# A change to a kernel

A Trainium2 kernel in Tile. Each change is traced through the code before it is run; then its result is given, and at the end why.

## The inputs

The reference program's inputs, by name, type and shape:

~~~text
x: float32 [4, 192, 128, 128]
L0_conv_w_qkv: float32 [768, 192, 1, 1]
L0_conv_w_dw: float32 [768, 1, 3, 3]
L0_conv_w_proj: float32 [192, 192, 1, 1]
L0_conv_w_fc1: float32 [12, 192, 1, 1]
L0_conv_b_fc1: float32 [12]
L0_conv_w_fc2: float32 [192, 12, 1, 1]
L0_conv_b_fc2: float32 [192]
L0_conv_temperature: float32 [8, 1, 1]
L1_conv_pos_w: float32 [192, 1, 3, 3]
L1_conv_pos_b: float32 [192]
L1_conv_qkv_w: float32 [576, 192]
L1_conv_proj_w: float32 [192, 192]
~~~

## The kernel

This version passes the check below. Lines that stand in the diff are not repeated here, as marked.

~~~python
from contextlib import ExitStack
import concourse.bass as bass
import concourse.tile as tile
from concourse import mybir
from concourse._compat import with_exitstack
F32 = mybir.dt.float32
BF16 = mybir.dt.bfloat16
AF = mybir.ActivationFunctionType
ALU = mybir.AluOpType
AX = mybir.AxisListType
B, C, H, W = 4, 192, 128, 128
HEADS0 = 8
CH0 = C // HEADS0
RED = 12
NPX = H * W
HALF = 96
G = 64
NG = 3
RB = 4
NB = H // RB
PX = RB * W
RING = 12
NT = 9
HD1 = 32
NS = NG * NT * 4
GT = NT * 4
QR = 28
def segments(row, n=RB):
    out, done = [], 0
    while done < n:
        slot = (row + done) % RING
        length = min(n - done, RING - slot)
# ... lines 33 to 50 stand in the diff
            nc.vector.scalar_tensor_tensor(
                out[:, o : o + n, :],
                ring[:, slot : slot + n, dx : dx + W],
                w[:, t : t + 1],
                out[:, o : o + n, :],
                ALU.mult,
                ALU.add,
            )
def rows3(t):
    return t.rearrange("p (r w) -> p r w", w=W)
@with_exitstack
def channel_attention_then_dilated_attention(ctx: ExitStack, tc: tile.TileContext, d, out: bass.AP):
# ... lines 63 to 142 stand in the diff
                    if i == NB - 1:
                        nc.vector.tensor_reduce(xrow[:, :, 0:1], xt[:, :, PX - W : PX], AX.X, ALU.add)
                if i == 0:
                    continue
# ... lines 147 to 270 stand in the diff
        rings = ctx.enter_context(tc.tile_pool(name="p2r", bufs=1))
        xp = ctx.enter_context(tc.tile_pool(name="p2x", bufs=3))
        w4 = ctx.enter_context(tc.tile_pool(name="p2a", bufs=4))
        w3 = ctx.enter_context(tc.tile_pool(name="p2b", bufs=3))
        w2 = ctx.enter_context(tc.tile_pool(name="p2c", bufs=2))
        w1 = ctx.enter_context(tc.tile_pool(name="p2d", bufs=1))
# ... lines 277 to 330 stand in the diff
                    mm3(pc, wp, m, xt, stop=False)
                    mm3(pc, mix, m, vs, start=False)
                    nc.scalar.activation(
                        hring[:, m, slot : slot + RB, 1 : W + 1], rows3(pc), AF.Identity, bias=bias[:, m : m + 1]
                    )
                if i == NB - 1:
                    nc.gpsimd.memset(hring[:, :, H % RING, :], 0.0)
            def position(i):
                ys = []
                for g in range(NG):
                    y = w4.tile([128, PX], F32, tag="y", name=f"y{p}_{i}_{g}")
                    dwconv_taps(
                        nc,
                        rows3(y),
                        hring[:, g],
                        posw[:, g, :],
                        i * RB,
                        lambda o, a, g=g: nc.scalar.activation(
                            o, a, AF.Identity, bias=posb[:, g : g + 1], scale=posw[:, g, 4:5]
                        ),
                    )
                    ys.append(y)
                return ys
            def qkv(i, ys):
                slot = i * RB % RING
                q = w2.tile([128, NG, PX], F32, tag="q", name=f"q{p}_{i}")
                qs[i] = q
                for g in range(NG):
                    pad = g + 1
                    for which, ring in ((0, None), (1, kring), (2, vring)):
                        pc = ps_c.tile([128, PX], F32, tag="pc", name=f"pq{p}_{i}_{g}_{which}")
                        mm3(pc, wqkv, which * NG + g, ys)
                        if ring is None:
                            nc.scalar.copy(q[:, g, :], pc)
                            continue
                        rows = ring[:, g, slot : slot + RB, :]
                        nc.scalar.copy(rows[:, :, 3 : 3 + W], rows3(pc))
                        nc.gpsimd.tensor_copy(rows[:, :, 3 - pad : 3], rows[:, :, 3 + pad : 3 : -1])
                        nc.gpsimd.tensor_copy(
                            rows[:, :, 3 + W : 3 + W + pad], rows[:, :, W + 1 : W + 1 - pad : -1]
                        )
                        cols = slice(3 - pad, 3 + W + pad)
                        if i == 0:
                            for r in range(1, pad + 1):
                                nc.gpsimd.tensor_copy(ring[:, g, RING - r, cols], ring[:, g, r, cols])
            def reflect_below():
                for g in range(NG):
                    pad = g + 1
                    cols = slice(3 - pad, 3 + W + pad)
                    for ring in (kring, vring):
                        for r in range(1, pad + 1):
                            nc.gpsimd.tensor_copy(
                                ring[:, g, (H - 1 + r) % RING, cols], ring[:, g, (H - 1 - r) % RING, cols]
                            )
            def windows(ring, i, g, t):
                dil = g + 1
                dy, dx = (t // 3 - 1) * dil, (t % 3 - 1) * dil
                for slot, n, o in segments(i * RB + dy):
                    yield ring[:, g, slot : slot + n, 3 + dx : 3 + dx + W], slice(o * W, (o + n) * W)
            def scores(i):
                q = qs.pop(i)
                sc = ps_s.tile([128, PX], F32, tag="sc", name=f"sc{p}_{i}")
                for n in range(NG * NT):
                    g, t = divmod(n, NT)
                    row, quad = divmod(n, 4)
                    prod = w3.tile([128, PX], F32, tag="prod", name=f"prod{p}_{i}_{n}")
                    for win, px in windows(kring, i, g, t):
                        nc.vector.tensor_mul(rows3(prod[:, px]), rows3(q[:, g, px]), win)
                    nc.tensor.matmul(
                        sc[quad * 32 : (quad + 1) * 32, :],
                        pick[:, QR - 4 * row : QR - 4 * row + 32],
                        prod,
                        start=row == 0,
                        stop=n + 4 >= NG * NT,
                    )
                s_sb = w1.tile([128, PX], F32, tag="s_sb", name=f"s{p}_{i}")
                nc.scalar.copy(s_sb, sc)
                return s_sb
            def softmax(i, s_sb):
                st = ps_s.tile([128, RB, NS], F32, tag="st", name=f"st{p}_{i}")
                for r in range(RB):
                    nc.tensor.matmul(st[:, r, :], s_sb[:, r * W : (r + 1) * W], order, start=True, stop=True)
                nh = RB * NG
                e = w2.tile([128, RB, NS], F32, tag="e", name=f"e{p}_{i}")
                mx = w2.tile([128, nh, 4], F32, tag="mx", name=f"mx{p}_{i}")
                sm = w2.tile([128, nh, 4], F32, tag="sm", name=f"sm{p}_{i}")
                by_tap = lambda a: a.rearrange("p r (g t f) -> p (r g) t f", t=NT, f=4)
                over = lambda a: a.rearrange("p r (g t f) -> p (r g) f t", t=NT, f=4)
                wide = lambda a: a.unsqueeze(2).to_broadcast([128, nh, NT, 4])
                nc.vector.tensor_reduce(mx, over(st), AX.X, ALU.max)
                nc.vector.tensor_sub(by_tap(e), by_tap(st), wide(mx))
                nc.scalar.activation(e, e, AF.Exp, scale=HD1**-0.5)
                nc.vector.reduce_sum(sm, over(e), axis=AX.X)
                nc.vector.reciprocal(sm, sm)
                nc.vector.tensor_mul(by_tap(e), by_tap(e), wide(sm))
                parts = w2.tile([128, RB, NG, 3, GT], BF16, tag="parts", name=f"parts{p}_{i}")
                part = lambda s: parts[:, :, :, s, :].rearrange("p r g c -> p (r g) c")
                whole = e.rearrange("p r (g c) -> p (r g) c", c=GT)
                nc.scalar.copy(part(0), whole)
                nc.vector.tensor_sub(whole, whole, part(0))
                nc.scalar.copy(part(1), whole)
                nc.vector.tensor_sub(part(2), whole, part(1))
                return parts
            def weights(i, parts):
                tr = []
                for g in range(NG):
                    pe = ps_s.tile([128, PX], BF16, tag="pe", name=f"pe{p}_{i}_{g}")
                    for r in range(RB):
                        nc.tensor.transpose(
                            pe[:NS, r * W : (r + 1) * W], parts[:, r, g].rearrange("p s c -> p (s c)"), ident16
                        )
                    e_sb = w1.tile([NS, PX], BF16, tag=f"e_sb{g}", name=f"e_sb{p}_{i}_{g}")
                    nc.scalar.copy(e_sb, pe[:NS, :])
                    tr.append(e_sb)
                return tr
            def mixed(i, e_sb):
                accs = []
                for g in range(NG):
                    acc = w4.tile([128, PX], F32, tag="acc", name=f"acc{p}_{i}_{g}")
                    for t in range(NT):
                        n = g * NT + t
                        ex = ps_e.tile([128, PX], F32, tag="ex", name=f"ex{p}_{i}_{n}")
                        nc.tensor.matmul(ex, spread[:, t, :], e_sb[g], start=True, stop=True)
                        term = acc
                        if t:
                            term = w3.tile([128, PX], F32, tag="term", name=f"term{p}_{i}_{n}")
                        for win, px in windows(vring, i, g, t):
                            nc.vector.tensor_mul(rows3(term[:, px]), rows3(ex[:, px]), win)
                        if t:
                            nc.gpsimd.tensor_add(acc, acc, term)
                    accs.append(acc)
                for m in range(NG):
                    pc = ps_c.tile([128, PX], F32, tag="pc", name=f"po{p}_{i}_{m}")
                    mm3(pc, wo, m, accs)
                    o = w3.tile([128, PX], F32, tag="o", name=f"o{p}_{i}_{m}")
                    nc.scalar.copy(o, pc)
                    for im in range(2):
                        nc.sync.dma_start(
                            out[2 * p + im, m * G : (m + 1) * G, i * RB : (i + 1) * RB, :].rearrange(
                                "c h w -> c (h w)"
# ... lines 471 to 480 stand in the diff
                    s_sb = scores(a)
                    e = softmax(a, s_sb)
                if 0 <= i - 1 < NB:
                    layer0(i - 1)
                if a >= 0:
                    e_sb = weights(a, e)
                ys = position(i - 2) if 0 <= i - 2 < NB else None
                if a >= 0:
                    mixed(a, e_sb)
                if ys is not None:
                    qkv(i - 2, ys)
# ... lines 492 to 498 stand in the diff
    order = np.zeros((128, NS), f)
    for col in range(NS):
        order[col // 4 % 4 * 32 + col // 16 * 4 + col % 4, col] = 1
    spread = np.zeros((3, NT, 4, NT, 4, HD1), f)
    for t in range(NT):
        for h in range(4):
            spread[:, t, h, t, h] = 1
# ... lines 506 to 513 stand in the diff
        "spread": spread.reshape(NS, NT, 128).astype(bf),
        "ident16": np.eye(128, dtype=f).astype(bf),
    }
def _laid_out(inputs):
    import numpy as np
    a = {k: np.asarray(v) for k, v in inputs.items()}
    wq = a["L0_conv_w_qkv"][:, :, 0, 0]
    dw = a["L0_conv_w_dw"][:, 0].reshape(4 * C, NT)
    wproj = a["L0_conv_w_proj"][:, :, 0, 0]
    w1 = a["L1_conv_qkv_w"]
    def halves(w):
        return w.reshape(2, HALF, -1).transpose(1, 0, 2)
    def twice(w):
        g = w.reshape(NG, G, -1).transpose(1, 0, 2)
        return np.concatenate([g, g])
    def pair(w):
        m = w.shape[0] // G
        t = w.reshape(m, G, NG, G).transpose(3, 2, 0, 1)
        z = np.zeros((2, G, NG, m, 2, G), w.dtype)
# ... lines 533 to 552 stand in the diff
        "wqkv": pair(w1),
        "wo": pair(a["L1_conv_proj_w"]),
        **_shapes_only(),
    }
    return {k: np.ascontiguousarray(v) for k, v in out.items()}
def build(arrays):
    import concourse.bacc as bacc
    nc = bacc.Bacc("TRN2", target_bir_lowering=False, num_devices=1)
    d = {
        n: nc.dram_tensor(f"in_{n}", a.shape, mybir.dt.from_np(a.dtype), kind="ExternalInput").ap()
        for n, a in arrays.items()
    }
    out = nc.dram_tensor("out_0", (B, C, H, W), F32, kind="ExternalOutput").ap()
    with tile.TileContext(nc) as tc:
        channel_attention_then_dilated_attention(tc, d, out)
    return nc
def kernel(**inputs):
    from concourse.bass_utils import run_bass_kernel_spmd
    arrays = _laid_out(inputs)
    nc = build(arrays)
    r = run_bass_kernel_spmd(nc, [{f"in_{n}": v for n, v in arrays.items()}], core_ids=[0])
    return r.results[0]["out_0"]
~~~

## The check

Each version is built for the chip and then run in the instruction-level simulator with its race detector on. The run must end, and the outputs must be finite and agree with the reference within bounds. A version can fail by a data race, a semaphore race, a deadlock, NaN or inf, wrong values, a read of memory that it has not written, or a refusal by the build. The simulator fills memory that was never written with NaN and refuses most reads of bytes that still belong to an earlier tile. Tile gives a tile its slot at its first write; tiles of one tag take their slots in the order in which the code first writes them, while other ready work may be reordered; a deadlock over slots is found when the kernel is built.

## Change 1, to the kernel above

~~~diff
--- before.py
+++ after.py
@@ -33,18 +33,11 @@
         out.append((slot, length, done))
         done += length
     return out
-def dwconv_taps(nc, out, ring, w, row, start, side=None):
+def dwconv_taps(nc, out, ring, w, row, start):
     slot = row % RING
     start(out, ring[:, slot : slot + RB, 1 : W + 1])
-    done = [4]
-    if side is not None:
-        for t in (3, 5):
-            term = rows3(side())
-            nc.scalar.activation(term, ring[:, slot : slot + RB, t - 3 : t - 3 + W], AF.Copy, scale=w[:, t : t + 1])
-            nc.gpsimd.tensor_add(out, out, term)
-            done.append(t)
     for t in range(NT):
-        if t in done:
+        if t == 4:
             continue
         dy, dx = t // 3 - 1, t % 3
         for slot, n, o in segments(row + dy):
@@ -63,80 +56,100 @@
     nc = tc.nc
     x = d["x"]
     const = ctx.enter_context(tc.tile_pool(name="const", bufs=1))
-    dram = ctx.enter_context(tc.tile_pool(name="dram", bufs=2, space=bass.MemoryType.DRAM))
+    dram = ctx.enter_context(tc.tile_pool(name="dram", bufs=1, space=bass.MemoryType.DRAM))
     def load(pool, name):
         t = pool.tile(list(d[name].shape), d[name].dtype, tag=name, name=name)
         nc.sync.dma_start(t, d[name])
         return t
-    ident = load(const, "ident")
     mixes, biases = [], []
     for p in range(B // 2):
         mix = const.tile([128, NG, NG, 128], F32, tag=f"mix{p}", name=f"mix{p}")
         nc.gpsimd.memset(mix, 0.0)
         mixes.append(mix)
         biases.append(const.tile([128, NG], F32, tag=f"bias{p}", name=f"bias{p}"))
-    first_pass(tc, d, x, load, dram, ident, mixes, biases)
-    second_pass(tc, d, x, load, ident, mixes, biases, out)
-def first_pass(tc, d, x, load, dram, ident, mixes, biases):
+    qk_dram = dram.tile([B, 2 * C, H, W], F32, tag="qk_dram", name="qk_dram")
+    v_dram = dram.tile([B, C, H, W], F32, tag="v_dram", name="v_dram")
+    mix_dram = dram.tile([B, C, C], F32, tag="mix_dram", name="mix_dram")
+    project(tc, d, x, load, qk_dram, v_dram, biases)
+    channel_attention(tc, d, load, qk_dram, mix_dram, mixes)
+    second_pass(tc, d, x, load, mixes, biases, v_dram, out)
+def project(tc, d, x, load, qk_dram, v_dram, biases):
     nc = tc.nc
     with ExitStack() as ctx:
         wts = ctx.enter_context(tc.tile_pool(name="p1w", bufs=1))
         rings = ctx.enter_context(tc.tile_pool(name="p1r", bufs=1))
         xs_p = ctx.enter_context(tc.tile_pool(name="p1x", bufs=4))
-        qk_p = ctx.enter_context(tc.tile_pool(name="p1q", bufs=6))
-        tr_p = ctx.enter_context(tc.tile_pool(name="p1t", bufs=6))
+        u_p = ctx.enter_context(tc.tile_pool(name="p1u", bufs=4))
+        v_p = ctx.enter_context(tc.tile_pool(name="p1v", bufs=6))
         junk_p = ctx.enter_context(tc.tile_pool(name="p1j", bufs=2))
-        side_p = ctx.enter_context(tc.tile_pool(name="p1z", bufs=6))
         st = ctx.enter_context(tc.tile_pool(name="p1s", bufs=2))
-        ps_u = ctx.enter_context(tc.tile_pool(name="p1pu", bufs=3, space=bass.MemoryType.PSUM))
-        ps_t = ctx.enter_context(tc.tile_pool(name="p1pt", bufs=3, space=bass.MemoryType.PSUM))
+        ps_u = ctx.enter_context(tc.tile_pool(name="p1pu", bufs=6, space=bass.MemoryType.PSUM))
         ps_g = ctx.enter_context(tc.tile_pool(name="p1pg", bufs=2, space=bass.MemoryType.PSUM))
-        wqk, dwqk = load(wts, "wqk"), load(wts, "dwqk")
-        wl, dwl = load(wts, "wl"), load(wts, "dwl")
-        wprojT, wprojI = load(wts, "wprojT"), load(wts, "eye")
+        wx, wx2, dwv = load(wts, "wx"), load(wts, "wx2"), load(wts, "dwv")
+        wl, wl2, dwl = load(wts, "wl"), load(wts, "wl2"), load(wts, "dwl")
+        wprojI, wprojT = load(wts, "eye"), load(wts, "wprojT")
         fc1T, bfc1, fc2T, bfc2 = (load(wts, n) for n in ("fc1T", "bfc1", "fc2T", "bfc2"))
-        tempr, mask = load(wts, "tempr"), load(wts, "mask")
         nc.vector.tensor_add(wprojI, wprojI, wprojT)
         ring = rings.tile([128, 3, RING, W + 2], F32, tag="ring", name="ring")
         nc.gpsimd.memset(ring, 0.0)
-        attn = rings.tile([HALF, 2, C], F32, tag="attn", name="attn")
-        nc.gpsimd.memset(attn, 0.0)
-        def first_tap(mt):
-            def start(o, i):
-                nc.scalar.activation(o, i, AF.Copy, scale=dwqk[:, mt, 4:5])
-            return start
-        def side():
-            return side_p.tile([128, PX], F32, tag="side", name="side")
-        for b in range(B):
-            gram = st.tile([HALF, 2, HALF], F32, tag="gram", name=f"gram{b}")
-            ssq = st.tile([128, 3, NB], F32, tag="ssq", name=f"ssq{b}")
-            xsum = st.tile([HALF, 2, NB], F32, tag="xsum", name=f"xsum{b}")
-            xcol = st.tile([HALF, 2, 2, H], F32, tag="xcol", name=f"xcol{b}")
-            xrow = st.tile([HALF, 2, 3], F32, tag="xrow", name=f"xrow{b}")
-            nc.gpsimd.memset(gram, 0.0)
+        for p in range(B // 2):
+            im0 = 2 * p
+            xsum = st.tile([128, 3, NB], F32, tag="xsum", name=f"xsum{p}")
+            xcol = st.tile([128, 3, 2, H], F32, tag="xcol", name=f"xcol{p}")
+            xrow = st.tile([128, 3, 3], F32, tag="xrow", name=f"xrow{p}")
             nc.gpsimd.memset(xrow, 0.0)
-            if b:
+            if p:
                 nc.gpsimd.memset(ring[:, :, RING - 1, :], 0.0)
             for i in range(NB + 1):
                 if i < NB:
-                    xt = xs_p.tile([HALF, 2, PX], F32, tag="xt", name=f"xt{b}_{i}")
+                    rows = slice(i * RB, (i + 1) * RB)
+                    xt = xs_p.tile([128, 3, PX], F32, tag="xt", name=f"xt{p}_{i}")
                     nc.sync.dma_start(
-                        xt, x[b, :, i * RB : (i + 1) * RB, :].rearrange("(s p) h w -> p s (h w)", p=HALF)
-                    )
+                        xt[:, 0:2, :], x[im0 : im0 + 2, 0:128, rows, :].rearrange("b c h w -> c b (h w)")
+                    )
+                    for im in range(2):
+                        nc.sync.dma_start(
+                            xt[im * G : (im + 1) * G, 2, :], x[im0 + im, 128:C, rows, :].rearrange("c h w -> c (h w)")
+                        )
                     slot = i * RB % RING
+                    us = [u_p.tile([128, 3, PX], F32, tag="us", name=f"us{p}_{i}_{im}") for im in range(2)]
                     for mt in range(3):
-                        pu = ps_u.tile([128, PX], F32, tag="pu", name=f"pu{b}_{i}_{mt}")
-                        for s in range(2):
-                            nc.tensor.matmul(
-                                pu, wqk[:, s, mt * 128 : (mt + 1) * 128], xt[:, s, :], start=s == 0, stop=s == 1
-                            )
-                        nc.scalar.copy(ring[:, mt, slot : slot + RB, 1 : W + 1], rows3(pu))
-                    for s in range(2):
-                        junk = junk_p.tile([128, PX], F32, tag="junk", name=f"jx{b}_{i}_{s}")
-                        nc.scalar.activation(junk[:HALF], xt[:, s, :], AF.Copy, accum_out=xsum[:, s, i : i + 1])
+                        cols = slice(mt * 128, (mt + 1) * 128)
+                        pus = [ps_u.tile([128, PX], F32, tag="pu", name=f"pu{p}_{i}_{mt}_{im}") for im in range(2)]
+                        for im in range(2):
+                            nc.tensor.matmul(pus[im], wx[:, cols], xt[:, im, :], start=True, stop=False)
+                        for im in range(2):
+                            half = slice(im * G, (im + 1) * G)
+                            nc.tensor.matmul(pus[im], wx2[half, cols], xt[half, 2, :], start=False, stop=True)
+                        for im in range(2):
+                            nc.scalar.copy(us[im][:, mt, :], pus[im])
+                    for im in range(2):
+                        nc.sync.dma_start(
+                            qk_dram[im0 + im, :, rows, :].rearrange("(m c) h w -> c m (h w)", c=128), us[im]
+                        )
+                    pus = [ps_u.tile([128, PX], F32, tag="pu", name=f"pv{p}_{i}_{im}") for im in range(3)]
+                    for im in range(2):
+                        nc.tensor.matmul(pus[im], wx[:, 2 * C : 2 * C + 128], xt[:, im, :], start=True, stop=False)
+                    for im in range(2):
+                        half = slice(im * G, (im + 1) * G)
+                        nc.tensor.matmul(
+                            pus[im], wx2[half, 2 * C : 2 * C + 128], xt[half, 2, :], start=False, stop=True
+                        )
+                    for im in range(2):
+                        half = slice(im * G, (im + 1) * G)
+                        nc.tensor.matmul(pus[2][half], wx[:, 2 * C + 128 :], xt[:, im, :], start=True, stop=False)
+                    for im in range(2):
+                        half = slice(im * G, (im + 1) * G)
+                        nc.tensor.matmul(
+                            pus[2][half], wx2[half, 2 * C + 128 :], xt[half, 2, :], start=False, stop=True
+                        )
+                    for k in range(3):
+                        nc.scalar.copy(ring[:, k, slot : slot + RB, 1 : W + 1], rows3(pus[k]))
+                    for k in range(3):
+                        junk = junk_p.tile([128, PX], F32, tag="junk", name=f"jx{p}_{i}_{k}")
+                        nc.scalar.activation(junk, xt[:, k, :], AF.Copy, accum_out=xsum[:, k, i : i + 1])
                         nc.gpsimd.tensor_copy(
-                            xcol[:, s, :, i * RB : (i + 1) * RB].rearrange("p c r -> p r c"),
-                            rows3(xt[:, s, :])[:, :, 0 : W : W - 1],
+                            xcol[:, k, :, rows].rearrange("p c r -> p r c"), rows3(xt[:, k, :])[:, :, 0 : W : W - 1]
                         )
                     if i == 0:
                         nc.vector.tensor_reduce(xrow[:, :, 2:3], xt[:, :, 0:W], AX.X, ALU.add)
@@ -147,124 +160,193 @@
                 j = i - 1
                 if i == NB:
                     nc.gpsimd.memset(ring[:, :, H % RING, :], 0.0)
-                qks = []
-                for mt in range(3):
-                    qk = qk_p.tile([128, PX], F32, tag="qk", name=f"qk{b}_{j}_{mt}")
-                    dwconv_taps(nc, rows3(qk), ring[:, mt], dwqk[:, mt, :], j * RB, first_tap(mt), side)
-                    junk = junk_p.tile([128, PX], F32, tag="junk", name=f"jq{b}_{j}_{mt}")
-                    nc.scalar.activation(junk, qk, AF.Square, accum_out=ssq[:, mt, j : j + 1])
-                    qks.append(qk)
-                pg = ps_g.tile([HALF, 2, HALF], F32, tag="pg", name=f"pg{b}_{j}")
-                qkTs = []
-                for r in range(RB):
-                    pt = ps_t.tile([128, 3, 128], F32, tag="pt", name=f"pt{b}_{j}_{r}")
-                    for mt in range(3):
-                        nc.tensor.transpose(pt[:, mt, :], qks[mt][:, r * W : (r + 1) * W], ident)
-                    qkT = tr_p.tile([128, 2 * C], F32, tag="qkT", name=f"qkT{b}_{j}_{r}")
-                    nc.scalar.copy(qkT, pt.rearrange("p m c -> p (m c)"))
-                    qkTs.append(qkT)
-                for s in range(2):
-                    for r in range(RB):
-                        nc.tensor.matmul(
-                            pg[:, s, :],
-                            qkTs[r][:, s * HALF : (s + 1) * HALF],
-                            qkTs[r][:, C + s * HALF : C + (s + 1) * HALF],
-                            start=r == 0,
-                            stop=r == RB - 1,
-                        )
-                nc.vector.tensor_add(gram, gram, pg)
-            small = lambda shape, name: st.tile(shape, F32, tag=name, name=f"{name}{b}")
+                vts = v_p.tile([128, 3, PX], F32, tag="vts", bufs=3, name=f"v{p}_{j}")
+                for k in range(3):
+                    dwconv_taps(
+                        nc,
+                        rows3(vts[:, k, :]),
+                        ring[:, k],
+                        dwv[:, k, :],
+                        j * RB,
+                        lambda o, a, k=k: nc.scalar.activation(o, a, AF.Copy, scale=dwv[:, k, 4:5]),
+                    )
+                rows = slice(j * RB, (j + 1) * RB)
+                nc.sync.dma_start(
+                    v_dram[im0 : im0 + 2, 0:128, rows, :].rearrange("b c h w -> c b (h w)"), vts[:, 0:2, :]
+                )
+                for im in range(2):
+                    nc.sync.dma_start(
+                        v_dram[im0 + im, 128:C, rows, :].rearrange("c h w -> c (h w)"), vts[im * G : (im + 1) * G, 2, :]
+                    )
+            gate_bias(nc, st, ps_g, p, xsum, xcol, xrow, wl, wl2, dwl, fc1T, bfc1, fc2T, bfc2, wprojI, biases[p])
+def gate_bias(nc, st, ps_g, p, xsum, xcol, xrow, wl, wl2, dwl, fc1T, bfc1, fc2T, bfc2, wprojI, bias):
+    small = lambda shape, name: st.tile(shape, F32, tag=name, name=f"{name}{p}")
+    tot = small([128, 3], "tot")
+    nc.vector.reduce_sum(tot, xsum, axis=AX.X)
+    col = small([128, 3, 2], "col")
+    nc.vector.reduce_sum(col, xcol, axis=AX.X)
+    reach = small([128, 3, 3, 3], "reach")
+    cut = small([128, 3, 3, 2], "cut")
+    nc.vector.tensor_sub(reach[:, :, :, 1], tot.unsqueeze(2).to_broadcast([128, 3, 3]), xrow)
+    for e, c in enumerate((1, 0)):
+        nc.vector.tensor_copy(cut[:, :, :, e], col[:, :, c : c + 1].to_broadcast([128, 3, 3]))
+        nc.vector.tensor_sub(cut[:, :, 0, e], cut[:, :, 0, e], xcol[:, :, c, H - 1])
+        nc.vector.tensor_sub(cut[:, :, 2, e], cut[:, :, 2, e], xcol[:, :, c, 0])
+        nc.vector.tensor_sub(reach[:, :, :, 2 * e], reach[:, :, :, 1], cut[:, :, :, e])
+    taps = lambda a: a.rearrange("p y x -> p (y x)")
+    pl = ps_g.tile([HALF, 2, 2, NT], F32, tag="pg", name=f"pl{p}")
+    for m in range(2):
+        cols = slice(m * HALF, (m + 1) * HALF)
+        for im in range(2):
+            half = slice(im * G, (im + 1) * G)
+            nc.tensor.matmul(pl[:, m, im, :], wl[:, cols], taps(reach[:, im]), start=True, stop=False)
+            nc.tensor.matmul(pl[:, m, im, :], wl2[half, cols], taps(reach[half, 2]), start=False, stop=True)
+    lt = small([HALF, 2, 2, NT], "lt")
+    nc.vector.tensor_mul(lt, pl, dwl.unsqueeze(2).to_broadcast([HALF, 2, 2, NT]))
+    pool = small([HALF, 2, 2], "pool")
+    nc.vector.reduce_sum(pool, lt, axis=AX.X)
+    nc.vector.tensor_scalar_mul(pool, pool, 1.0 / NPX)
+    pf = ps_g.tile([RED, 2], F32, tag="pg", name=f"pf{p}")
+    for s in range(2):
+        nc.tensor.matmul(pf, fc1T[:, s, :], pool[:, s, :], start=s == 0, stop=s == 1)
+    hid = small([RED, 2], "hid")
+    nc.vector.tensor_scalar(hid, pf, bfc1, 0.0, ALU.add, ALU.max)
+    pf2 = ps_g.tile([HALF, 2, 2], F32, tag="pg", name=f"pf2{p}")
+    for m in range(2):
+        nc.tensor.matmul(pf2[:, m, :], fc2T[:, m * HALF : (m + 1) * HALF], hid, start=True, stop=True)
+    gate, sig = small([HALF, 2, 2], "gate"), small([HALF, 2, 2], "sig")
+    nc.vector.tensor_add(gate, pf2, bfc2.unsqueeze(2).to_broadcast([HALF, 2, 2]))
+    nc.scalar.activation(sig, gate, AF.Sigmoid)
+    nc.vector.tensor_mul(gate, gate, sig)
+    pb = ps_g.tile([128, NG], F32, tag="pg", name=f"pb{p}")
+    for im in range(2):
+        for m in range(NG):
+            for s in range(2):
+                nc.tensor.matmul(
+                    pb[im * G : (im + 1) * G, m : m + 1],
+                    wprojI[:, s, m * G : (m + 1) * G],
+                    gate[:, s, im : im + 1],
+                    start=s == 0,
+                    stop=s == 1,
+                )
+    nc.vector.tensor_copy(bias, pb)
+def channel_attention(tc, d, load, qk_dram, mix_dram, mixes):
+    nc = tc.nc
+    with ExitStack() as ctx:
+        wts = ctx.enter_context(tc.tile_pool(name="paw", bufs=1))
+        band_p = ctx.enter_context(tc.tile_pool(name="pab", bufs=3))
+        u_p = ctx.enter_context(tc.tile_pool(name="pau", bufs=3))
+        q_p = ctx.enter_context(tc.tile_pool(name="paq", bufs=2))
+        k_p = ctx.enter_context(tc.tile_pool(name="pak", bufs=1))
+        st = ctx.enter_context(tc.tile_pool(name="pas", bufs=2))
+        fin = ctx.enter_context(tc.tile_pool(name="paf", bufs=1))
+        ps_c = ctx.enter_context(tc.tile_pool(name="papc", bufs=4, space=bass.MemoryType.PSUM))
+        ps_g = ctx.enter_context(tc.tile_pool(name="papg", bufs=2, space=bass.MemoryType.PSUM))
+        ps_s = ctx.enter_context(tc.tile_pool(name="paps", bufs=2, space=bass.MemoryType.PSUM))
+        same, fold, ones = load(wts, "same"), load(wts, "fold"), load(wts, "ones")
+        wph, tempr = load(wts, "wph"), load(wts, "temp")
+        logits = fin.tile([CH0, B, HEADS0, CH0], F32, tag="logits", name="logits")
+        nq = fin.tile([CH0, B, HEADS0], F32, tag="nq", name="nq")
+        nk = fin.tile([CH0, B, HEADS0, CH0], F32, tag="nk", name="nk")
+        def convolved(hd, which, pool):
+            c0 = which * C + hd * CH0
+            full = pool.tile([128, CH0, B, W], F32, tag="conv", name=f"conv{which}_{hd}")
+            stats = st.tile([128, B, CH0, 6], F32, tag=f"stats{which}", name=f"stats{which}_{hd}")
+            for c4 in range(0, CH0, 4):
+                band = band_p.tile([128, 4, 3, 128], F32, tag="band", name=f"band{which}_{hd}_{c4}")
+                nc.sync.dma_start(band, d["bands"][:, c0 + c4 : c0 + c4 + 4])
+                u = u_p.tile([128, 4, B, W], F32, tag="u", name=f"u{which}_{hd}_{c4}")
+                for b in range(B):
+                    nc.sync.dma_start(
+                        u[:, :, b, :], qk_dram[b, c0 + c4 : c0 + c4 + 4].rearrange("c h w -> h c w")
+                    )
+                for c in range(4):
+                    pc = ps_c.tile([128, B, W], F32, tag="pc", name=f"pc{which}_{hd}_{c4}_{c}")
+                    nc.tensor.matmul(pc, band[:, c, 1, :], u[:, c], start=True, stop=False)
+                    nc.tensor.matmul(
+                        pc[:, :, 1:W], band[:, c, 0, :], u[:, c, :, 0 : W - 1], start=False, stop=False
+                    )
+                    nc.tensor.matmul(
+                        pc[:, :, 0 : W - 1], band[:, c, 2, :], u[:, c, :, 1:W], start=False, stop=True
+                    )
+                    nc.scalar.copy(full[:, c4 + c], pc)
+                    for b in range(B):
+                        nc.vector.bn_stats(stats[:, b, c4 + c, :], full[:, c4 + c, b, :])
+            flat = stats.rearrange("p b c s -> p (b c) s")
+            sq = st.tile([128, B, CH0], F32, tag=f"sq{which}", name=f"sq{which}_{hd}")
+            sqf = sq.rearrange("p b c -> p (b c)")
+            nc.vector.tensor_mul(flat[:, :, 1:5:3], flat[:, :, 1:5:3], flat[:, :, 1:5:3])
+            nc.vector.tensor_add(sqf, flat[:, :, 1], flat[:, :, 4])
+            nc.vector.tensor_scalar_mul(sqf, sqf, float(W // 2))
+            nc.vector.tensor_add(sqf, sqf, flat[:, :, 2])
+            nc.vector.tensor_add(sqf, sqf, flat[:, :, 5])
+            return full, sq
+        def products(hd, q, sq, k, sk):
+            gram = ps_g.tile([HALF, B, HALF], F32, tag="gram", name=f"gram{hd}")
+            for b in range(B):
+                for w in range(0, W, 4):
+                    nc.tensor.matmul(
+                        gram[:, b, :], q[:, :, b, w : w + 4], k[:, :, b, w : w + 4], start=w == 0, stop=w + 4 == W
+                    )
+            kept = st.tile([HALF, B * CH0, 4], F32, tag="kept", name=f"kept{hd}")
+            nc.vector.tensor_mul(
+                kept,
+                gram.rearrange("p b (c w) -> p (b c) w", w=4),
+                same.unsqueeze(1).to_broadcast([HALF, B * CH0, 4]),
+            )
+            part = st.tile([HALF, B * CH0], F32, tag="part", name=f"part{hd}")
+            nc.vector.reduce_sum(part, kept, axis=AX.X)
+            sm = ps_s.tile([CH0, 2 * B * CH0 + B], F32, tag="sm", name=f"sm{hd}")
+            nc.tensor.matmul(sm[:, : B * CH0], fold, part, start=True, stop=True)
+            nc.tensor.matmul(
+                sm[:, B * CH0 : 2 * B * CH0], ones[:, :CH0], sk.rearrange("p b c -> p (b c)"), start=True, stop=True
+            )
+            for b in range(B):
+                nc.tensor.matmul(
+                    sm[:, 2 * B * CH0 + b : 2 * B * CH0 + b + 1], sq[:, b, :], ones[:, :1], start=True, stop=True
+                )
+            by_image = lambda a: a.rearrange("p (b c) -> p b c", b=B)
+            nc.vector.tensor_copy(logits[:, :, hd, :], by_image(sm[:, : B * CH0]))
+            nc.vector.tensor_copy(nk[:, :, hd, :], by_image(sm[:, B * CH0 : 2 * B * CH0]))
+            nc.vector.tensor_copy(nq[:, :, hd], sm[:, 2 * B * CH0 :])
+        for hd in range(HEADS0):
+            q, sq = convolved(hd, 0, q_p)
+            k, sk = convolved(hd, 1, k_p)
+            products(hd, q, sq, k, sk)
+        for n in (nq, nk):
+            flat = n.rearrange("p b h -> p (b h)") if n is nq else n.rearrange("p b h c -> p (b h c)")
+            nc.scalar.activation(flat, flat, AF.Sqrt)
+            nc.vector.tensor_scalar_max(flat, flat, 1e-12)
+            nc.vector.reciprocal(flat, flat)
+        nc.vector.tensor_mul(nq, nq, tempr.unsqueeze(1).to_broadcast([CH0, B, HEADS0]))
+        nh = B * HEADS0
+        rows = logits.rearrange("p b h c -> p (b h) c")
+        wide = lambda a: a.unsqueeze(2).to_broadcast([CH0, nh, CH0])
+        nc.vector.tensor_mul(rows, rows, nk.rearrange("p b h c -> p (b h) c"))
+        nc.vector.tensor_mul(rows, rows, wide(nq.rearrange("p b h -> p (b h)")))
+        top, tot = fin.tile([CH0, nh], F32, tag="top", name="top"), fin.tile([CH0, nh], F32, tag="tot", name="tot")
+        nc.vector.tensor_reduce(top, rows, AX.X, ALU.max)
+        nc.vector.tensor_sub(rows, rows, wide(top))
+        nc.scalar.activation(rows, rows, AF.Exp)
+        nc.vector.reduce_sum(tot, rows, axis=AX.X)
+        nc.vector.reciprocal(tot, tot)
+        nc.vector.tensor_mul(rows, rows, wide(tot))
+        for b in range(B):
+            mixed = fin.tile([CH0, HEADS0, C], F32, tag="mixed", bufs=2, name=f"mixed{b}")
+            for hd in range(0, HEADS0, 2):
+                pm = ps_c.tile([128, B, W], F32, tag="pc", name=f"pm{b}_{hd}")
+                two = pm.rearrange("p b w -> p (b w)")[:CH0, : 2 * C].rearrange("p (h o) -> p h o", h=2)
+                for e in range(2):
+                    nc.tensor.matmul(two[:, e, :], logits[:, b, hd + e, :], wph[:, hd + e, :], start=True, stop=True)
+                nc.vector.tensor_copy(mixed[:, hd : hd + 2, :], two)
+            nc.sync.dma_start(mix_dram[b].rearrange("(h c) o -> c h o", c=CH0), mixed)
             p0 = (b % 2) * G
-            mix, bias = mixes[b // 2], biases[b // 2]
-            rn = small([128, 3], "rn")
-            nc.vector.reduce_sum(rn, ssq, axis=AX.X)
-            nc.scalar.activation(rn, rn, AF.Sqrt)
-            nc.vector.tensor_scalar_max(rn, rn, 1e-12)
-            nc.vector.reciprocal(rn, rn)
-            rnd = dram.tile([2 * C], F32, tag="rnd", name=f"rnd{b}")
-            nc.sync.dma_start(rnd.rearrange("(m p) -> p m", p=128), rn)
-            rq = small([HALF, 2], "rq")
-            rk = small([HALF, C], "rk")
-            nc.sync.dma_start(rq, rnd[0:C].rearrange("(s p) -> p s", p=HALF))
-            nc.sync.dma_start(rk, rnd[C : 2 * C].unsqueeze(0).to_broadcast([HALF, C]))
-            nc.vector.tensor_mul(rq, rq, tempr)
-            for s in range(2):
-                a = small([HALF, HALF], "a")
-                nc.vector.scalar_tensor_tensor(
-                    a, gram[:, s, :], rq[:, s : s + 1], rk[:, s * HALF : (s + 1) * HALF], ALU.mult, ALU.mult
+            for k in range(NG):
+                nc.sync.dma_start(
+                    mixes[b // 2][p0 : p0 + G, k, :, p0 : p0 + G],
+                    mix_dram[b, k * G : (k + 1) * G, :].rearrange("c (m o) -> c m o", o=G),
                 )
-                nc.vector.tensor_add(a, a, mask)
-                nm, sm = small([HALF, 1], "nm"), small([HALF, 1], "sm")
-                nc.vector.tensor_reduce(nm, a, AX.X, ALU.max, negate=True)
-                nc.scalar.activation(a, a, AF.Exp, bias=nm, accum_out=sm)
-                nc.vector.reciprocal(sm, sm)
-                nc.vector.tensor_scalar_mul(attn[:, s, s * HALF : (s + 1) * HALF], a, sm)
-            for k in range(NG):
-                pm = ps_u.tile([128, PX], F32, tag="pu", name=f"pm{b}_{k}")
-                for s in range(2):
-                    nc.tensor.matmul(
-                        pm[p0 : p0 + G, :C],
-                        attn[:, s, k * G : (k + 1) * G],
-                        wprojT[:, s, :],
-                        start=s == 0,
-                        stop=s == 1,
-                    )
-                nc.vector.tensor_copy(
-                    mix[p0 : p0 + G, k, :, p0 : p0 + G], pm[p0 : p0 + G, :C].rearrange("p (m o) -> p m o", o=G)
-                )
-            tot = small([HALF, 2], "tot")
-            nc.vector.reduce_sum(tot, xsum, axis=AX.X)
-            col = small([HALF, 2, 2], "col")
-            nc.vector.reduce_sum(col, xcol, axis=AX.X)
-            reach = small([HALF, 2, 3, 3], "reach")
-            cut = small([HALF, 2, 3, 2], "cut")
-            nc.vector.tensor_sub(reach[:, :, :, 1], tot.unsqueeze(2).to_broadcast([HALF, 2, 3]), xrow)
-            for e, c in enumerate((1, 0)):
-                nc.vector.tensor_copy(cut[:, :, :, e], col[:, :, c : c + 1].to_broadcast([HALF, 2, 3]))
-                nc.vector.tensor_sub(cut[:, :, 0, e], cut[:, :, 0, e], xcol[:, :, c, H - 1])
-                nc.vector.tensor_sub(cut[:, :, 2, e], cut[:, :, 2, e], xcol[:, :, c, 0])
-                nc.vector.tensor_sub(reach[:, :, :, 2 * e], reach[:, :, :, 1], cut[:, :, :, e])
-            pool = small([HALF, 2], "pool")
-            pl = ps_g.tile([HALF, 2, HALF], F32, tag="pg", name=f"pl{b}")
-            for m in range(2):
-                for s in range(2):
-                    nc.tensor.matmul(
-                        pl[:, m, :NT],
-                        wl[:, s, m * HALF : (m + 1) * HALF],
-                        reach[:, s].rearrange("p y x -> p (y x)"),
-                        start=s == 0,
-                        stop=s == 1,
-                    )
-            lt = small([HALF, 2, NT], "lt")
-            nc.vector.tensor_mul(lt, pl[:, :, :NT], dwl)
-            nc.vector.reduce_sum(pool, lt, axis=AX.X)
-            nc.vector.tensor_scalar_mul(pool, pool, 1.0 / NPX)
-            pf = ps_g.tile([HALF, 2, HALF], F32, tag="pg", name=f"pf{b}")
-            for s in range(2):
-                nc.tensor.matmul(pf[:RED, 0, 0:1], fc1T[:, s, :], pool[:, s : s + 1], start=s == 0, stop=s == 1)
-            hid = small([RED, 1], "hid")
-            nc.vector.tensor_scalar(hid, pf[:RED, 0, 0:1], bfc1, 0.0, ALU.add, ALU.max)
-            pf2 = ps_g.tile([HALF, 2, HALF], F32, tag="pg", name=f"pf2{b}")
-            for m in range(2):
-                nc.tensor.matmul(
-                    pf2[:, m, 0:1], fc2T[:, m * HALF : (m + 1) * HALF], hid, start=True, stop=True
-                )
-            gate, sig = small([HALF, 2], "gate"), small([HALF, 2], "sig")
-            nc.vector.tensor_add(gate, pf2[:, :, 0], bfc2)
-            nc.scalar.activation(sig, gate, AF.Sigmoid)
-            nc.vector.tensor_mul(gate, gate, sig)
-            pb = ps_t.tile([128, 3, 128], F32, tag="pt", name=f"pb{b}")
-            for m in range(NG):
-                for s in range(2):
-                    nc.tensor.matmul(
-                        pb[p0 : p0 + G, m, 0:1],
-                        wprojI[:, s, m * G : (m + 1) * G],
-                        gate[:, s : s + 1],
-                        start=s == 0,
-                        stop=s == 1,
-                    )
-            nc.vector.tensor_copy(bias[p0 : p0 + G, :], pb[p0 : p0 + G, :, 0])
-def second_pass(tc, d, x, load, ident, mixes, biases, out):
+def second_pass(tc, d, x, load, mixes, biases, v_dram, out):
     nc = tc.nc
     with ExitStack() as ctx:
         wts = ctx.enter_context(tc.tile_pool(name="p2w", bufs=1))
@@ -277,54 +359,32 @@
         ps_c = ctx.enter_context(tc.tile_pool(name="p2pc", bufs=2, space=bass.MemoryType.PSUM))
         ps_e = ctx.enter_context(tc.tile_pool(name="p2pe", bufs=3, space=bass.MemoryType.PSUM))
         ps_s = ctx.enter_context(tc.tile_pool(name="p2ps", bufs=1, space=bass.MemoryType.PSUM))
-        wv, wp, wqkv, wo = (load(wts, n) for n in ("wv", "wp", "wqkv", "wo"))
-        dwv, posw, posb = (load(wts, n) for n in ("dwv", "posw", "posb"))
+        wp, wqkv, wo = (load(wts, n) for n in ("wp", "wqkv", "wo"))
+        posw, posb = (load(wts, n) for n in ("posw", "posb"))
         pick, order, spread, ident16 = (load(wts, n) for n in ("pick", "order", "spread", "ident16"))
         nc.vector.tensor_scalar_add(posw[:, :, 4], posw[:, :, 4], 1.0)
-        uring = rings.tile([128, NG, RING, W + 2], F32, tag="uring", name="uring")
         hring = rings.tile([128, NG, RING, W + 2], F32, tag="hring", name="hring")
         kring = rings.tile([128, NG, RING, W + 6], F32, tag="kring", name="kring")
         vring = rings.tile([128, NG, RING, W + 6], F32, tag="vring", name="vring")
-        nc.gpsimd.memset(uring, 0.0)
         nc.gpsimd.memset(hring, 0.0)
         def mm3(ps, w, m, rhs, start=True, stop=True):
             for k in range(NG):
                 nc.tensor.matmul(ps, w[:, k, m, :], rhs[k], start=start and k == 0, stop=stop and k == NG - 1)
         for p in range(B // 2):
             mix, bias = mixes[p], biases[p]
-            xts, qs = {}, {}
+            qs = {}
             if p:
-                nc.gpsimd.memset(uring[:, :, RING - 1, :], 0.0)
                 nc.gpsimd.memset(hring[:, :, RING - 1, :], 0.0)
-            def conv_v(i):
+            def layer0(i):
                 xt = xp.tile([128, NG, PX], F32, tag="xt", name=f"x{p}_{i}")
-                for im in range(2):
-                    nc.sync.dma_start(
-                        xt[im * G : (im + 1) * G],
-                        x[2 * p + im, :, i * RB : (i + 1) * RB, :].rearrange("(g c) h w -> c g (h w)", c=G),
-                    )
-                xts[i] = [xt[:, k, :] for k in range(NG)]
-                slot = i * RB % RING
-                for m in range(NG):
-                    pc = ps_c.tile([128, PX], F32, tag="pc", name=f"pu{p}_{i}_{m}")
-                    mm3(pc, wv, m, xts[i])
-                    nc.scalar.copy(uring[:, m, slot : slot + RB, 1 : W + 1], rows3(pc))
-                if i == NB - 1:
-                    nc.gpsimd.memset(uring[:, :, H % RING, :], 0.0)
-            def layer0(i):
-                vs = []
-                for g in range(NG):
-                    v = w3.tile([128, PX], F32, tag="v", name=f"v{p}_{i}_{g}")
-                    dwconv_taps(
-                        nc,
-                        rows3(v),
-                        uring[:, g],
-                        dwv[:, g, :],
-                        i * RB,
-                        lambda o, a, g=g: nc.scalar.activation(o, a, AF.Copy, scale=dwv[:, g, 4:5]),
-                    )
-                    vs.append(v)
-                xt = xts.pop(i)
+                vt = xp.tile([128, NG, PX], F32, tag="vt", name=f"v{p}_{i}")
+                for t, of in ((xt, x), (vt, v_dram)):
+                    for im in range(2):
+                        nc.sync.dma_start(
+                            t[im * G : (im + 1) * G],
+                            of[2 * p + im, :, i * RB : (i + 1) * RB, :].rearrange("(g c) h w -> c g (h w)", c=G),
+                        )
+                xt, vs = ([t[:, k, :] for k in range(NG)] for t in (xt, vt))
                 slot = i * RB % RING
                 for m in range(NG):
                     pc = ps_c.tile([128, PX], F32, tag="pc", name=f"ph{p}_{i}_{m}")
@@ -471,10 +531,8 @@
                             ),
                             o[im * G : (im + 1) * G, :],
                         )
-            for i in range(NB + 4):
+            for i in range(1, NB + 4):
                 a = i - 4
-                if i < NB:
-                    conv_v(i)
                 if a == NB - 1:
                     reflect_below()
                 if a >= 0:
@@ -492,7 +550,6 @@
 def _shapes_only():
     import numpy as np
     f = np.float32
-    head = np.arange(HALF) // CH0
     eye = np.eye(C, dtype=f).reshape(2, HALF, C).transpose(1, 0, 2)
     pick = np.zeros((128, QR + 32), f)
     pick[np.arange(128), QR + np.arange(128) // HD1] = 1
@@ -506,8 +563,9 @@
     import ml_dtypes
     bf = ml_dtypes.bfloat16
     return {
-        "ident": np.eye(128, dtype=f),
-        "mask": np.where(head[:, None] == head[None, :], 0.0, -1e30).astype(f),
+        "same": np.tile(np.eye(4, dtype=f), (CH0, 1)),
+        "fold": np.repeat(np.eye(CH0, dtype=f), 4, axis=0),
+        "ones": np.ones((128, CH0), f),
         "eye": eye,
         "pick": pick,
         "order": order,
@@ -533,20 +591,32 @@
         z[0, :, :, :, 0] = t
         z[1, :, :, :, 1] = t
         return z.reshape(128, NG, m, 128)
+    def rest(w):
+        return np.concatenate([w[128:], w[128:]])
+    def by_tile(w):
+        return np.stack([w[:128], w[:128], rest(w)], axis=1)
+    bands = np.zeros((H, 2 * C, 3, H), dw.dtype)
+    taps = dw[: 2 * C].reshape(2 * C, 3, 3)
+    for dy in range(3):
+        o = np.arange(max(0, 1 - dy), min(H, H + 1 - dy))
+        bands[o + dy - 1, :, :, o] = taps[:, dy, :]
+    wx = wq[: 3 * C].T
     out = {
         "x": a["x"],
-        "wqk": halves(wq[: 2 * C].T),
-        "dwqk": dw[: 2 * C].reshape(3, 128, NT).transpose(1, 0, 2),
-        "wl": halves(wq[3 * C :].T),
+        "wx": wx[:128],
+        "wx2": rest(wx),
+        "bands": bands,
+        "wl": wq[3 * C :].T[:128],
+        "wl2": rest(wq[3 * C :].T),
         "dwl": halves(dw[3 * C :]),
         "wprojT": halves(wproj.T),
         "fc1T": halves(a["L0_conv_w_fc1"][:, :, 0, 0].T),
         "bfc1": a["L0_conv_b_fc1"].reshape(RED, 1),
         "fc2T": a["L0_conv_w_fc2"][:, :, 0, 0].T,
         "bfc2": a["L0_conv_b_fc2"].reshape(2, HALF).T,
-        "tempr": np.repeat(a["L0_conv_temperature"].reshape(-1), CH0).reshape(2, HALF).T,
-        "wv": pair(wq[2 * C : 3 * C]),
-        "dwv": twice(dw[2 * C : 3 * C]),
+        "temp": np.broadcast_to(a["L0_conv_temperature"].reshape(1, HEADS0), (CH0, HEADS0)),
+        "wph": wproj.T.reshape(HEADS0, CH0, C).transpose(1, 0, 2),
+        "dwv": by_tile(dw[2 * C : 3 * C]),
         "wp": pair(wproj),
         "posw": twice(a["L1_conv_pos_w"].reshape(C, NT)),
         "posb": twice(a["L1_conv_pos_b"].reshape(C, 1))[:, :, 0],
~~~

### Trace

1. The diff, hunk by hunk.
- `dwconv_taps` loses `side`; tap 4 comes from `start` and eight taps run on VectorE.
- The driver drops `ident` and adds DRAM tiles `qk_dram`, `v_dram`, `mix_dram`. `first_pass` becomes `project` and `channel_attention`.
- `project` works on image pairs: pools p1w to p1s, `ps_u` bufs=6, `ps_g` bufs=2, tags `xt`, `us`, `vts`, `pu`, `pg`.
- `gate_bias` holds the pooled branch for two images on 128 partitions.
- `channel_attention` adds pools paw, pab, pau, paq, pak, pas, paf and PSUM papc 4, papg 2, paps 2.
- `second_pass` loses `uring`, `wv`, `dwv` and `conv_v`. `layer0` loads `xt` and `vt`, and the loop starts at 1.
- The host arrays are re-laid: `bands`, `wx`, `wx2`, `wl2`, `wph`, `temp`, `same`, `fold`, `ones`.

2. `dwconv_taps`: after `start`, t runs over 0..8 except 4. All remaining callers pass six arguments and no `side`, `position` included. The work matches what the old code did without `side`.

3. `project`, PSUM use. `pus` are [128, 512] fp32, one bank each. 6 + 2 banks make 8, which fits. Per band, each mt writes two `pu` tiles and the v part three. Each is copied by ScalarE before its slot returns. In the v part, `pus[0..2]` are all first written by matmuls before any copy, needing three of six slots.

4. `pus[2][half]`: im=0 writes partitions 0-63 and im=1 writes 64-127. The starts therefore clear quadrants 0-1 and then 2-3, and neither clears the other. The closing matmuls use rows 0-63 and rows 64-127, which are different row tiles in one bank. Could they conflict? The Trainium skill quotes that different row tiles may not access one bank at the same time, while its measured collision was in one bank × quadrant. Here the quadrants differ, so this stays a possible hazard that the printed lines do not settle.

5. Space in `project`, per partition: `ring` 3·12·130·4 = 18720, `xt` 4·6144 = 24576, `us` 4·6144 = 24576, `vts` 3·6144 = 18432, junk 4096, weights near 10 KB, statistics near 8 KB, const near 9 KB. This comes to about 118 KB, far below the limit.

6. Pooled branch: `xt[:, 0:2]` holds channels 0-127 of both images and `xt[half, 2]` channels 128-191 of image im. The pair `wl[:, cols]` with `reach[:, im]` and `wl2[half, cols]` with `reach[half, 2]` covers all 192 channels. Each group in `pl` closes before the next start, so clearing bits loses no sum. `bias` is written on 64-partition halves of `pb`, then copied whole. Values agree.

7. `channel_attention`, convolution. `bands[o+dy-1, :, :, o]` puts input row o+dy-1 against output row o. The middle matmul with start=True covers all 512 columns, and the other two add to 4 × 127 column subsets whose bits are set. Column w receives u[w-1] by tap dx=0 and u[w+1] by dx=2, so the arithmetic is right.

8. PSUM there: `pc` 4·128·4 = 2048 B, `gram` 4·96·4 = 1536 B, `sm` (192+4)·4 = 784 B. Each fits one bank, and 4+2+2 = 8 banks.

9. SBUF there, per partition. Does it fit? Each tag reserves its bufs times its largest tile:
- `conv` is [128, 24, 4, 128] fp32: 12288·4 = 49152 B. `q_p` bufs=2 gives 98304, `k_p` bufs=1 gives 49152, together 147456.
- `band` is 4·3·128·4 = 6144, times 3 = 18432. Running total 165888.
- `u` is 4·4·128·4 = 8192, times 3 = 24576. Running total 190464.
- `stats0`, `stats1`: 4·24·6·4 = 2304, two tags, two bufs = 9216. Running total 199680.
- `sq0`, `sq1`: 384·4 = 1536. `kept`: 1536·2 = 3072. `part`: 384·2 = 768. Running total 205056.
- `logits` 3072, `nk` 3072, `nq` 128, `top` and `tot` 256. Running total 211584.
- `mixed` 8·192·4 = 6144, bufs=2, 12288. Running total 223872.
- paw: `wph` 8·192·4 = 6144, `same` 16, `fold` 96, `ones` 96, `temp` 32 = 6384. Running total 230256.
- const stays open: two `mix` of 3·3·128·4 = 4608 give 9216, two biases 24. Total 239496 B.
The Trainium skill's SBUF page gives 224 KiB = 229376 B active, and about 208 KiB = 212992 B after the descriptor scratch. The total is over both, by 26504 B against the usable figure, before padding.

10. Is the count mistaken somewhere? `project`'s pools are closed by its `ExitStack`, and none of them is counted above. Reserving fewer partitions saves nothing, since the allocator takes the bytes on all 128. Could reuse by lifetime help? Taking away the late `mixed`, `top` and `tot` leaves 226952 B, still over 212992. Those remaining tags all belong to pools held open across the head loop. As a measure of the method, the old `second_pass` sums as follows: rings 76032, `xt` 18432, w4 16384, w3 24576, w2 near 21.7 KB, w1 5120, weights near 31 KB, const near 9.8 KB. That is about 203 KB, which fits under 212992, consistent with it having passed.

11. Remaining places. `second_pass` loses `uring` 18720, `wv` 4608 and `v` 6144 and gains `vt` 18432, so it shrinks. In `layer0`, channel g·64+c goes to partition im·64+c, matching `pair`. The loop from i=1 reaches `layer0(0)` first and `layer0(31)` at i=32, so no band is lost. `mix_dram` is written as "(h c) o" and read by k·64 channels, and its `mixes` blocks sit on a zeroed tile; Tile tracks both dependencies.

12. Weighing. The row-tile pair in `pus[2]` is only possible, and would be met at run time. The space excess in `channel_attention` is fixed by printed shapes and buffer counts, holds on every schedule, and is met while building. The forecast is that the build refuses the kernel for lack of SBUF space.

Verdict before the run: the build refuses it (chance of passing: 5 in 100).

### Result

The version was refused by the build.

~~~text
AssertionError: matmul: the stationary operand (lhsT) lowers to [[12288, 128], [512, 24], [1, 4]], which must be a [K, M] pattern with exactly one free dimension (got 3 dims including the partition dim); slice or rearrange lhsT so its free dims merge (the compiler back end: "RHS AP can only have one free dimension")
  line 637, in build: channel_attention_then_dilated_attention(tc, d, out)
  line 74, in channel_attention_then_dilated_attention: channel_attention(tc, d, load, qk_dram, mix_dram, mixes)
  line 315, in channel_attention: products(hd, q, sq, k, sk)
  line 288, in products: nc.tensor.matmul(
~~~

## Trying a fix

The message refuses the stationary operand `q[:, :, b, w : w + 4]` in `products`. The `conv` tile that change 1 brought in is `[128, CH0, B, W]`, so channels lie B·W = 512 elements apart while the slice holds 4 adjacent columns. `[512, 24]` and `[1, 4]` would merge only with a channel step of 4. A repair must lay the 96 values of one image and column group side by side in channel-column order, because `same` and `fold` expect that order; a new layout of `conv` does so without more matmuls. `bn_stats` can then read the contiguous `pc[:, b, :]`. No other printed stationary operand has two free dimensions. Step 9's space excess is separate and stands behind this refusal: 239496 B against 212992 B, so `q_p` gives up one 49152 B buffer.

~~~diff
--- before.py
+++ after.py
@@ -237,5 +237,5 @@
         band_p = ctx.enter_context(tc.tile_pool(name="pab", bufs=3))
         u_p = ctx.enter_context(tc.tile_pool(name="pau", bufs=3))
-        q_p = ctx.enter_context(tc.tile_pool(name="paq", bufs=2))
+        q_p = ctx.enter_context(tc.tile_pool(name="paq", bufs=1))
         k_p = ctx.enter_context(tc.tile_pool(name="pak", bufs=1))
         st = ctx.enter_context(tc.tile_pool(name="pas", bufs=2))
@@ -251,5 +251,5 @@
         def convolved(hd, which, pool):
             c0 = which * C + hd * CH0
-            full = pool.tile([128, CH0, B, W], F32, tag="conv", name=f"conv{which}_{hd}")
+            full = pool.tile([128, B, W // 4, HALF], F32, tag="conv", name=f"conv{which}_{hd}")
             stats = st.tile([128, B, CH0, 6], F32, tag=f"stats{which}", name=f"stats{which}_{hd}")
             for c4 in range(0, CH0, 4):
@@ -270,7 +270,9 @@
                         pc[:, :, 0 : W - 1], band[:, c, 2, :], u[:, c, :, 1:W], start=False, stop=True
                     )
-                    nc.scalar.copy(full[:, c4 + c], pc)
+                    nc.scalar.copy(
+                        full[:, :, :, (c4 + c) * 4 : (c4 + c + 1) * 4], pc.rearrange("p b (w f) -> p b w f", f=4)
+                    )
                     for b in range(B):
-                        nc.vector.bn_stats(stats[:, b, c4 + c, :], full[:, c4 + c, b, :])
+                        nc.vector.bn_stats(stats[:, b, c4 + c, :], pc[:, b, :])
             flat = stats.rearrange("p b c s -> p (b c) s")
             sq = st.tile([128, B, CH0], F32, tag=f"sq{which}", name=f"sq{which}_{hd}")
@@ -287,5 +289,5 @@
                 for w in range(0, W, 4):
                     nc.tensor.matmul(
-                        gram[:, b, :], q[:, :, b, w : w + 4], k[:, :, b, w : w + 4], start=w == 0, stop=w + 4 == W
+                        gram[:, b, :], q[:, b, w // 4, :], k[:, b, w // 4, :], start=w == 0, stop=w + 4 == W
                     )
             kept = st.tile([HALF, B * CH0, 4], F32, tag="kept", name=f"kept{hd}")
~~~

Both matmul operands become contiguous 96-element rows, in the order that `same` and `fold` use. Each `conv` tile still takes 49152 B, and one `q_p` buffer less brings 239496 B to 190344 B. The next head's q waits for the previous `products`, which has no dependence on it, so no slot deadlock arises. `bn_stats` now reads PSUM, which VectorE may do. The row tiles that share the bank of `pus[2]` and the code after `products`, not yet built, remain the risks. Chance of passing: 80 in 100.

The patched version failed with a data race.

~~~text
PsumBankConflict: PSUM bank conflict (core 0): PE WRITE(pl0_3086) and the earlier PE WRITE(pl0_3086) both use PSUM bank 6, partitions 0-31, and nothing orders them: the earlier instruction is PE instruction #699 and engine PE is only synchronized with PE instructions through #691. PSUM collision: two Tensor Engine matmuls from different row tiles (stationary operands at SBUF partitions 0 and 64, tiling mode 64x128) write the same PSUM bank quadrant (partitions 0-95 and 0-95) without ordering. The PE array runs different row tiles of one tiling mode concurrently; on trn2 this is NRT error 1004 (PSUM_COLLISION) at 4 or more fp32 columns per matmul and silently wrong sums at 1-2 columns. Order the two with a semaphore wait, or put them on different banks. (neuron-cc's scheduler fences such pairs, in a pass concourse does not run; Tile serializes the accesses to each PSUM bank.)
[cut]
~~~

### A second try, on top of the first

The first refusal is gone, and the simulator now meets a race that it hid. The cut message says that two PE writes of `pl0`, from stationary operands at partitions 0 and 64 in mode 64x128, share bank 6 with no order between them. In `gate_bias`, which change 1 added, `wl2[half, cols]` starts at 0 for im=0 and at 64 for im=1, each time with 96 output partitions in the one tile `pl`. The full-height `wl` matmul between them is no wait. Step 6 weighed only the clearing of bits. The images need separate banks: one `pl` tile each, for which the two `pg` slots suffice, keeps every half-height write of a bank on one row tile. `pus[0]` and `pus[1]` already have separate tiles, and `pus[2]` separates its row tiles by quadrant.

~~~diff
--- before.py
+++ after.py
@@ -195,13 +195,13 @@
         nc.vector.tensor_sub(reach[:, :, :, 2 * e], reach[:, :, :, 1], cut[:, :, :, e])
     taps = lambda a: a.rearrange("p y x -> p (y x)")
-    pl = ps_g.tile([HALF, 2, 2, NT], F32, tag="pg", name=f"pl{p}")
-    for m in range(2):
-        cols = slice(m * HALF, (m + 1) * HALF)
-        for im in range(2):
-            half = slice(im * G, (im + 1) * G)
-            nc.tensor.matmul(pl[:, m, im, :], wl[:, cols], taps(reach[:, im]), start=True, stop=False)
-            nc.tensor.matmul(pl[:, m, im, :], wl2[half, cols], taps(reach[half, 2]), start=False, stop=True)
     lt = small([HALF, 2, 2, NT], "lt")
-    nc.vector.tensor_mul(lt, pl, dwl.unsqueeze(2).to_broadcast([HALF, 2, 2, NT]))
+    for im in range(2):
+        half = slice(im * G, (im + 1) * G)
+        pl = ps_g.tile([HALF, 2, NT], F32, tag="pg", name=f"pl{p}_{im}")
+        for m in range(2):
+            cols = slice(m * HALF, (m + 1) * HALF)
+            nc.tensor.matmul(pl[:, m, :], wl[:, cols], taps(reach[:, im]), start=True, stop=False)
+            nc.tensor.matmul(pl[:, m, :], wl2[half, cols], taps(reach[half, 2]), start=False, stop=True)
+        nc.vector.tensor_mul(lt[:, :, im, :], pl, dwl)
     pool = small([HALF, 2, 2], "pool")
     nc.vector.reduce_sum(pool, lt, axis=AX.X)
~~~

Each `pl` tile now takes half-height weights from one start partition only, and a later tile in its bank waits for the VectorE product that reads it. `lt` keeps its layout, so `pool` is unchanged. `pg` still has two slots, each tile is read before a third is needed, and no bank is added. Values in `channel_attention`, above all the new `conv` order and `bn_stats` from PSUM, have not yet been checked by a run, which leaves the main risk. Chance of passing: 85 in 100.

The patched version passed the check.

The patch cures the fault for the check: the passing run confirms the operand layout and the split `pl` together, with no run on a chip. It gives up overlap of one head's q with the previous `products`. No run kept `q_p` at bufs=2 beside the new layout, so the space excess stays unproven.

"A repair must lay" in "channel-column order" is too strong: `same` and `fold` could be reordered. "The images need separate banks" overlooks the semaphore wait that the message offers. "Step 6 weighed only the clearing of bits" is false: it also checked channel cover. "Every half-height write of a bank" holds per tile; slots are reused.

## Why change 1 failed

The rule that decides the refusal comes from the message: the stationary operand of a matmul is a [K, M] pattern with one free dimension. Before the change, `first_pass` sliced adjacent columns of `qkT`, whose channels lay side by side after the transposes, so every stationary operand there had one free dimension.

The second fault falls under another rule. The Trainium skill's PSUM page says that different row tiles of one tiling mode may not write one bank × quadrant at the same time, and that software has to keep them apart; within one tile, Tile adds only queue order between two TensorE accesses to a bank. The old pooled branch took one image at a time, and its `wl[:, s, ...]` slices all started at partition 0, so no second row tile wrote to its `pl`. Packing two images over 128 partitions removed that protection.

On a chip. The build refuses this version, so no program exists and nothing reaches a chip.

The trace in hindsight. The forecast named the right outcome by a wrong cause: lack of SBUF space. Step 9 decided it. Its bytes recount correctly to 239496, which is 26504 over 212992, but the build stopped earlier, so whether space would also be refused was not run. The patched version counts 190344, so its pass does not settle that either.

Step 12 is false in "The forecast is that the build refuses the kernel for lack of SBUF space". No step examined the operands of `products`; steps 7 to 9 took only the convolution, banks and space.

Step 4 asked the right question about row tiles, but of `pus[2]`, whose lines the patched version leaves as they were and which passed the check. The rule that step 4 quotes is for a whole bank, so that pass does not show the pair in `pus[2]` to be safe on a chip. Step 6 did not put the same question to `pl`, where the row tiles share quadrants and the race was found.

To carry over. When a new matmul slices its stationary operand from a multi-dimensional tile, write out its lowered [step, count] pairs and see that the free dims merge into one. Do this even after a space sum already predicts a refusal. When stationary operands start at different partitions, list the bank and quadrants that each output writes.
